# A change to a kernel

A Trainium2 kernel in raw Bass. Each change is traced through the code before it is run; then its result is given, and at the end why.

## The inputs

From the reference program:

~~~python
kernel_name = 'mk_vit_tower_cls_d1_tok_img256_r4_d1f86f'
~~~

The reference program's inputs, by name, type and shape:

~~~text
x: float32 [64, 64, 64, 1]
cls_tok: float32 [1, 1, 64]
L0_tok_p_w: float32 [3, 32]
L0_tok_p_b: float32 [32]
L0_tok_fw1: float32 [4, 32, 32, 12, 12, 2]
L0_tok_fw2: float32 [4, 32, 32, 12, 12, 2]
L0_tok_w_w: float32 [4, 32, 32]
L0_tok_w_b: float32 [4, 32]
L0_tok_bn_g: float32 [4, 32]
L0_tok_bn_b: float32 [4, 32]
L0_tok_q_w: float32 [32, 1]
L0_tok_q_b: float32 [1]
L0_attn_kln_weight: float32 [8, 1, 8]
L0_attn_kln_bias: float32 [8, 1, 8]
L0_attn_vln_weight: float32 [8, 1, 8]
L0_attn_vln_bias: float32 [8, 1, 8]
L0_ffn_router_w: float32 [8, 64]
L0_ffn_w1: float32 [8, 64, 64]
L0_ffn_b1: float32 [8, 64]
L0_ffn_w2: float32 [8, 64, 64]
L0_ffn_b2: float32 [8, 64]
~~~

## The kernel

This version passes the check below. Parts that the changes do not touch are left out, as marked.

~~~python
import numpy as np
import concourse.bass as bass
from concourse import mybir
from contextlib import ExitStack
BATCH, SIDE, CHANNELS, LAYERS = 64, 64, 32, 4
KX_HALF, KY = 12, 12
KX = 2 * KX_HALF
KYH = KY // 2
POSITIONS = SIDE * SIDE
SAMPLES = BATCH * POSITIONS
QUAD = 4
QUADS = BATCH // QUAD
FEATURE_ROWS = 3
PASSES = LAYERS - 1
# ... lines 15 to 19 left out
TOKENS = SIDE + 1
LN_EPS = 1e-5
SLOTS = BATCH // 2 + 1
GRID_LINE = np.linspace(0.0, 1.0, SIDE, dtype=np.float32)
GRID_SPREAD = float(np.mean((GRID_LINE.astype(np.float64) - 0.5) ** 2))
def transform_tables():
    kx = np.concatenate([np.arange(KX_HALF), [-KX_HALF], -np.arange(1, KX_HALF)]).astype(np.float64)
    ky = np.arange(KY, dtype=np.float64)
    pos = np.arange(SIDE, dtype=np.float64)
    ang = 2 * np.pi * np.outer(pos, ky) / SIDE
    fy = np.zeros((2, QUAD, 32, 2, KY, QUAD))
    for half in range(2):
        for j in range(QUAD):
            fy[half, j, :, 0, :, j] = np.cos(ang[half * 32:half * 32 + 32])
            fy[half, j, :, 1, :, j] = -np.sin(ang[half * 32:half * 32 + 32])
    fy = fy.reshape(2, 128, 96).transpose(1, 0, 2)
    fyt = np.zeros((QUAD, 32, 2, 32))
    for half in range(2):
        fyt[:, :, half, 0:KY] = np.cos(ang[half * 32:half * 32 + 32])
        fyt[:, :, half, KY:2 * KY] = -np.sin(ang[half * 32:half * 32 + 32])
    ang = 2 * np.pi * np.outer(pos, kx) / SIDE
    fx = np.zeros((2, SIDE, 2, KX))
    fx[0, :, 0], fx[1, :, 0] = np.cos(ang), np.sin(ang)
    fx[0, :, 1], fx[1, :, 1] = -np.sin(ang), np.cos(ang)
    fx2 = np.zeros((2, 4, 16, 2, 2, 2, 2, KX))
    for tile in range(4):
        for i in range(16):
            h, bb = tile // 2, tile % 2
            g, xx = i // 4, i % 4
            for layout, x in ((0, 16 * tile + i), (1, 16 * g + 8 * h + 4 * bb + xx)):
                for s in range(2):
                    fx2[layout, tile, i, s, :, s] = fx[:, x]
    fx2 = fx2.reshape(2, 128, 192).transpose(1, 0, 2)
    order = (np.arange(4)[:, None] + 4 * np.arange(16)[None, :]).reshape(-1)
    ang = 2 * np.pi * np.outer(kx, pos[order]) / SIDE
    ix = np.zeros((2, KX, 2, SIDE))
    ix[0, :, 0], ix[1, :, 0] = np.cos(ang), -np.sin(ang)
    ix[0, :, 1], ix[1, :, 1] = np.sin(ang), np.cos(ang)
    ix2 = np.zeros((128, 128))
# ... lines 59 to 69 stand in the diff
    grids[1] = GRID_LINE[None, :]
    p = np.arange(128)
    ident = np.eye(128, dtype=np.float32)
    average = (p[:, None] % 32 == p[None, :] % 32).astype(np.float32) / QUAD
    image_of = (p[:, None] // 32 == np.arange(32)[None, :]).astype(np.float32)
    split_rows = (p[:, None] % 64 == np.arange(32)[None, :]).astype(np.float32)
    head = np.arange(64) // HEAD_DIM
    heads = (head[:, None] == head[None, :]).astype(np.float32) / np.float32(TOKENS)
    heads = np.concatenate([heads, heads])
    sign = np.zeros((128, 1), np.float32)
    sign[0:32], sign[32:64] = 0.5, -0.5
    real = (p < 32).astype(np.float32)[:, None]
    ones = np.ones((128, 1), np.float32)
    line = np.tile(GRID_LINE - np.float32(0.5), (128, 1))
    picks = np.tile(np.repeat(np.eye(EXPERTS, dtype=np.float32), 64, axis=1), (3, 1))
    falling = np.tile(np.arange(EXPERTS, 0, -1, dtype=np.float32), (128, 1))
    return (grids.reshape(FEATURE_ROWS, POSITIONS),
            np.ascontiguousarray(np.concatenate([ident, average, image_of, heads, falling, split_rows, sign, real,
                                                 ones, line], axis=1)), picks)
def tower_kernel(nc, images, p_rows, p_cols, mode_w, conv_w, conv_t, layer_cols, q_cols, cls_tok, head_rows,
                 router_t, w1_t, b1_cols, w2_rows, b2_rows, fy_d, fx_d, fyt_d, fx2_d, ix_d, iy_d, grids_d, masks_d,
# ... lines 91 to 97 left out
    dram = lambda name, shape: nc.dram_tensor(name, shape, fp32, kind="Internal").ap()
    maps_d = dram("maps", [PASSES, QUADS, 128, POSITIONS])
    mixed_d = dram("mixed_modes", [2 * KX, KYH, CHANNELS, 2 * BATCH])
    half_d = dram("half_inverse", [KY * 2, 4, 16, BATCH * CHANNELS])
    proj_d = dram("projected_modes", [4, KY * KX_HALF * BATCH])
    line_d = dram("projected_half", [KY * 2, 4, 16, BATCH])
    tok_d = dram("token_maps", [BATCH, 8, 512])
    ctx = ExitStack()
    with ctx:
        def sem(name):
            return ctx.enter_context(nc.semaphore(name))
        def sems(name, n=2):
            return [sem(f"{name}{i}") for i in range(n)]
# ... lines 111 to 117 left out
        ps = ctx.enter_context(nc.psum_tensor("ps", [128, 8, 512], fp32))
        view = lambda at, n: arena[:, at:at + n]
        A_MODES = 0
        A_RING = A_MODES + BATCH * KY * KX_HALF
        A_OUT = A_RING + RING * 768
# ... lines 123 to 137 left out
        gtile = [t.rearrange("p (x n) -> p x n", x=16) for t in xhalf]
# ... lines 139 to 141 left out
        last_modes = view(A_G, KY * 768).rearrange("p (y n) -> p y n", y=KY)
        img = view(A_P, POSITIONS)
        first_map = view(A_OUT, POSITIONS)
        part = view(A_OUT + POSITIONS, 48 * CHANNELS).rearrange("p (k c) -> p k c", c=CHANNELS)
# ... lines 146 to 149 left out
        feats = [inputs_r[:, u * POSITIONS:(u + 1) * POSITIONS] for u in range(2)]
        exphigh, explow = small_r[:, 0:1024], small_r[:, 1024:2048]
        packed = view(A_RING, 2560)
        kx_last = view(A_RING + 2560, 768)
        x_last = view(A_RING, 768)
        g_last = view(A_RING + 3328, 1024).rearrange("p (x b) -> p x b", x=16)
        lines = view(A_RING, 2048)
        stream = [*h_out, *h_in, view(A_MODES, POSITIONS), view(A_MODES + POSITIONS, POSITIONS)]
        top = [A_SMALL]
        def take(n):
            top[0] += n
            return view(top[0] - n, n)
        fy = take(192).rearrange("p (h n) -> p h n", h=2)
        fx = take(48)
# ... lines 164 to 170 stand in the diff
        head_mask, falling, split_rows = masks[:, 288:352], masks[:, 352:360], masks[:, 360:392]
        sign, real, ones, line = masks[:, 392:393], masks[:, 393:394], masks[:, 394:395], masks[:, 395:459]
        conv_all = take(128 * (LAYERS + 1))
        wbd = [conv_all[:, 128 * l:128 * l + 128] for l in range(LAYERS)]
        wbd_t = conv_all[:, 128 * LAYERS:]
        lcols = [take(3) for _ in range(LAYERS)]
        qcols = take(2)
        p0, prow = take(32), take(32)
        pcol = take(4)
        prt = take(128)
        p0c, prc = take(32), take(32)
        sums_x2 = take(64)
        sums_oo, sums_ox = take(KY), take(KY)
        weighed = take(KY)
        gam = take(3)
        gam_all = take(6)
        by_x, by_y, junk_x, junk_y = (take(64) for _ in range(4))
        first_row, junk_row = take(64), take(64)
        cols2 = take(2)
        (x2_sum, m_sum, pair_sum, zero_sum, r1, r2, r3, mean, var, root, inv, t2, t4, qp, q4, qbias, eps_col,
         skip_sum, square_sum, unused, f1, f2, f3, f4) = (take(1) for _ in range(24))
        scale = [take(1) for _ in range(LAYERS)]
        shift = [take(1) for _ in range(LAYERS)]
        placed = take(124)
        mode_q = take(32)
        hrows = take(256)
# ... lines 197 to 199 left out
        layer_in = sem("layer_in")
        tables_in, late_in, zeroed, grids_in = sem("tables_in"), sem("late_in"), sem("zeroed"), sem("grids_in")
        img_turned, part_full, spect_full = sem("img_turned"), sem("part_full"), sem("spect_full")
        part_a, part_v, spect_a, spect_v = sem("part_a"), sem("part_v"), sem("spect_a"), sem("spect_v")
        exp_ready, prt_ready, prod_full, conv_exp = sem("exp_ready"), sem("prt_ready"), sem("prod_full"), sem("conv_exp")
        exp_high, exp_low = sem("exp_high"), sem("exp_low")
        squared, gam_ready, gam_full, gam_read = sem("squared"), sem("gam_ready"), sem("gam_full"), sem("gam_read")
        spread_full_0, spread_ev_0 = sem("first_full"), sems("first_ev")
        first_st = sem("first_st")
        f_in, f_high, f_low = sems("f_in"), sem("f_high"), sem("f_low")
        modes_st = sems("modes_st")
        w_in, signed = sems("w_in", RING), sem("signed")
        mix_full, mix_ev, mix_sq = sem("mix_full"), sem("mix_ev"), sem("mix_sq")
        x2_full, x2_ev = sem("x2_full"), sem("x2_ev")
        mix_st, kx_in = sems("mix_st"), sems("kx_in")
        ix_full, ix_ev, ix_st, ix_head = sem("ix_full"), sems("ix_ev"), sems("ix_st"), sem("ix_head")
        cols_ready, cols_full, var_ready, root_ready = (sem("cols_ready"), sem("cols_full"), sem("var_ready"),
                                                        sem("root_ready"))
        norm_ready = sem("norm_ready")
        ld = [sems("ld_a"), sems("ld_b")]
        g_in = sems("g_in")
        map_st = sems("map_st")
        a_full, a_free = sems("a_full"), sems("a_free")
        h_turned, y_full, y_turned = sem("h_turned"), sem("y_full"), sem("y_turned")
        xs_full, xs_ev = sem("xs_full"), sem("xs_ev")
        q_ready, q_full, q_read = sem("q_ready"), sem("q_full"), sem("q_read")
        z_ready = sem("z_ready")
        pm_full, pm_ev, pm_st = sem("pm_full"), sem("pm_ev"), sem("pm_st")
        kl_in, xl_full, xl_ev, xl_st, gl_in = sem("kl_in"), sem("xl_full"), sem("xl_ev"), sem("xl_st"), sem("gl_in")
        stream_in, fin_full = sems("stream_in", 6), sem("fin_full")
        bank_full, bank_ev, line_st = sem("bank_full"), sem("bank_ev"), sem("line_st")
        vchain = sem("vchain")
        COLS = SLOTS * DIM
        MAPS = (BATCH // 2) * DIM
        TCOLS = SLOTS * 128
        as_slots = lambda t: t.rearrange("p (s d) -> p s d", d=DIM)
        as_heads = lambda t: t.rearrange("p (g d) -> p g d", d=HEAD_DIM)
        top[0] = A_P
        h0, n1, dev, sq, kk, vk, hsum = (take(COLS) for _ in range(7))
        pick = take(256).bitcast(bf16)
        b2p = [take(DIM // 2).bitcast(bf16) for _ in range(3)]
        assert top[0] <= A_SMALL
        top[0] = 0
        n1t = take(TCOLS)
        hid = [n1t] + [take(TCOLS) for _ in range(EXPERTS // 2 - 1)]
        combt = take(TCOLS // 2).bitcast(bf16)
# ... lines 246 to 266 left out
        tok_in, cls_in = sem("tok_in"), sem("cls_in")
        ln_sum, ln_root = sem("ln_sum"), sem("ln_root")
        n1_ready, kv_ready = sem("n1_ready"), sem("kv_ready")
        n2_ready = sem("n2_ready")
        job_full = sems("job_full")
        job_ev = sems("job_ev")
        n2_high = sem("n2_high")
        parted = sem("parted")
        exp_out = sem("exp_out")
        spread_full, spread_ev = sem("spread_full"), sem("spread_ev")
        split_ready = sem("split_ready")
        out_ready = sem("out_ready")
        stored = sem("stored")
# ... lines 280 to 299 left out
        def sync_late_constants(sp):
            for i in range(2):
                rows = slice(64 * i, 64 * i + 64)
                sp.dma_start(router[rows], router_t).then_inc(tok_in, 16)
                sp.dma_start(w1[rows].rearrange("p (e f) -> p e f", e=EXPERTS), w1_t).then_inc(tok_in, 16)
# ... lines 305 to 324 left out
        def spans(a, n):
            return slice(a, a + n), slice(HEADS * a, HEADS * (a + n))
# ... lines 327 to 336 left out
        def scalar_tokens(act):
            def evac(k, dst, rows, width):
                wait_full(act, k)
                src = ps[0:rows, bank(k):bank(k) + 4, :].rearrange("p b n -> p (b n)")[:, 0:width]
# ... lines 341 to 355 left out
            def gelu(p):
                for i, (at, n) in enumerate(PARTS):
# ... lines 358 to 368 left out
        def tensor_tokens(pe):
            def begin(k):
                pe.wait_ge(job_ev[k % 2], k // 2)
            def cols(k, rows, width):
                return ps[rows, bank(k):bank(k) + 4, :].rearrange("p b n -> p (b n)")[:, 0:width]
            def turn(k, tiles, source, rows):
                begin(k)
                for i, t in enumerate(tiles):
                    last = nc.tensor.transpose(cols(k, rows, 2048)[:, 128 * i:128 * i + 128], source[:, t, :],
# ... lines 378 to 380 left out
            low, high = slice(0, 64), slice(64, 128)
# ... lines 382 to 384 left out
            for k, tiles in zip((J_N1T, J_N1T2, J_N1C), groups):
                turn(k, tiles, as_slots(n1), low)
# ... lines 387 to 391 left out
            for e, k in ((0, J_KV), (1, J_KV2)):
                begin(k)
                rows = slice(64 * e, 64 * e + 64)
                for t in range(BATCH // 2):
                    last = nc.tensor.matmul(cols(k, low, 2048)[:, 64 * t:64 * t + 64], k3[rows, t, :],
                                            v3[rows, t, :], start=True, stop=True)
                last.then_inc(job_full[k % 2], 1)
            for k, tiles in ((J_ATT, groups[0]), (J_ATT2, groups[1])):
                for e in range(2):
# ... lines 401 to 403 left out
                    for i, t in enumerate(tiles):
                        last = nc.tensor.matmul(cols(k, slice(64 * e, 64 * e + 64), 2048)[:, 64 * i:64 * i + 64],
# ... lines 406 to 419 left out
            for i, (k, tiles) in enumerate(zip((J_N2T, J_N2T2, J_N2C), groups)):
                pe.wait_ge(n2_ready, i + 1)
                begin(k)
                for j, t in enumerate(tiles):
                    for rows in (low, high):
                        last = nc.tensor.matmul(cols(k, rows, 2048)[:, 128 * j:128 * j + 128], as_slots(n2)[:, t, :],
# ... lines 426 to 431 left out
            for t in range(SLOTS):
                for i, part in enumerate((rth, rtl)):
                    last = nc.tensor.matmul(cols(J_LOG, slice(0, 128), 264)[:, 8 * t:8 * t + 8],
                                            n2r[:, 128 * t:128 * t + 128], part, start=(i == 0), stop=(i == 1))
            last.then_inc(job_full[J_LOG % 2], 1)
            def up(p):
                for i, (at, n) in enumerate(PARTS):
                    k = J_UP + 3 * p + i
                    begin(k)
                    for j, part in enumerate((w1h, w1l)):
                        for c in range(0, n, 512):
                            w = min(512, n - c)
                            last = nc.tensor.matmul(ps[:, bank(k) + c // 512, 0:w], part[:, 128 * p:128 * p + 128],
# ... lines 445 to 449 left out
            for i, tiles in enumerate(groups):
                turn(J_CT + i, tiles, comb3, slice(0, 24))
            for i in range(3):
                wait_evacuated(pe, J_CT + i)
            def second_layer(k, step, c, width, parts, first, last_one):
                weights, tokens = step
                for i, (at, n) in enumerate(parts):
# ... lines 457 to 464 left out
            for p in range(EXPERTS // 2):
                for j, (at, n) in enumerate(SPREAD):
# ... lines 467 to 475 left out
                    if j < 4:
                        if p == 0:
                            for i, bias in enumerate(biases):
# ... lines 479 to 486 left out
            for i, step in enumerate(biases + experts):
# ... lines 488 to 490 left out
            for c in range(16):
                last = nc.tensor.transpose(cols(J_OUT + 2, slice(0, 128), 2048)[:, 128 * c:128 * c + 128],
# ... lines 493 to 495 left out
            nc.tensor.transpose(cols(J_OUT + 3, slice(0, 128), 64), outt[0:64, 2048:2176], ident[0:64, 0:64])\
                .then_inc(job_full[(J_OUT + 3) % 2], 1)
        def vector_first_norms(dve, link, a, n, k):
            sl, hd = spans(a, n)
            at = slice(DIM * a, DIM * (a + n))
# ... lines 501 to 532 left out
        def vector_chain(dve, links):
# ... lines 534 to 537 left out
            for i, (a, n) in enumerate(NORMED):
# ... lines 539 to 544 left out
            dve.wait_ge(fin_full, QUADS)
# ... lines 546 to 561 left out
            def last_norm(i, a, n):
                x3, d3, q3 = (as_slots(t)[:, a:a + n, :] for t in (h1, dev, sq))
                at = slice(DIM * a, DIM * (a + n))
# ... lines 565 to 589 left out
            for i, (k, (at, n)) in enumerate(zip((J_N2T, J_N2T2, J_N2C), PARTS)):
# ... lines 591 to 643 left out
            for p in range(EXPERTS // 2):
                for j, (at, n) in enumerate(SPREAD):
# ... lines 646 to 654 left out
            for i in range(2):
                here = slice(1024 * i, 1024 * i + 1024)
# ... lines 657 to 661 left out
        def layout(l):
            return l % 2
        SETS = {}
        order = []
        for q in range(QUADS + 1):
            for h in range(2):
                if q < QUADS:
# ... lines 669 to 671 left out
        for i, key in enumerate(order):
# ... lines 673 to 676 left out
        def quad_of(l, q):
            return QUADS * l + q
        def slot_use(l, q):
            return QUADS // 2 * l + q // 2
        def mode_of(l, ky):
            return KY * l + ky
        def stores_before(l):
            return 16 * QUADS * l
        def mix_order(l):
            steps = []
            for p in range(KYH):
                steps += [("mix", 2 * p), ("mix", 2 * p + 1)]
                if p and l < PASSES and p < KYH - 1:
                    steps.append(("inverse", p - 1))
            if l < PASSES:
                steps += [("sums", 0), ("inverse", KYH - 2), ("norm", 0), ("inverse", KYH - 1)]
            else:
                steps += [("sums", 0), ("norm", 0)]
# ... lines 695 to 700 stand in the diff
        block = ctx.enter_context(nc.Block())
        @block.sync
        def _(sp):
            for dst, src in ((img[0:BATCH, :], images), (fy.rearrange("p h n -> p (h n)"), fy_d), (fx, fx_d),
                             (masks, masks_d), (p0, p_rows[0:1, :].broadcast_to([128, 32]))):
                sp.dma_start(dst, src).then_inc(tables_in, 16)
            for j in range(QUAD):
                sp.dma_start(pcol[32 * j:32 * j + 32, :], p_cols).then_inc(tables_in, 16)
            sp.wait_ge(zeroed, 4)
            for row in (BATCH, 96):
                sp.dma_start(img[row:row + FEATURE_ROWS, :], grids_d).then_inc(grids_in, 16)
            sp.dma_start(prow[BATCH:BATCH + FEATURE_ROWS, :], p_rows[1:4, :]).then_inc(grids_in, 16)
            def features(u):
                for row in (0, 64):
# ... lines 715 to 732 left out
            def store_columns(ky, a, b, done):
                sp.dma_start(half_d[2 * ky:2 * ky + 2].rearrange("r x g n -> (r x g) n")[:, a:b],
# ... lines 735 to 746 left out
                    sp.wait_ge(ix_full, 2 * mode_of(l, 2 * (p - 2) + 1) + 2)
                for h in range(2):
                    sp.dma_start(kxin[p % 2][64 * h:64 * h + 48].rearrange("k (o n) -> k o n", o=16),
                                 mixed_d[:, p, 16 * h:16 * h + 16, :]).then_inc(kx_in[p % 2], 16)
            def store_inverse(l, ky):
                for g in range(2):
                    sp.wait_ge(ix_ev[g], mode_of(l, ky) + 1)
                if ky < KY - 1:
                    store_columns(ky, 0, 2048, ix_st[ky % 2])
                else:
                    store_columns(ky, 0, HEAD, ix_head)
            def input_load(l, q, h):
                sp.dma_start(half(h_in[q % 2], h), maps_d[l - 1, q, :, 2048 * h:2048 * h + 2048])\
# ... lines 760 to 766 stand in the diff
                    store_modes(l, p)
# ... lines 768 to 775 stand in the diff
                            store_inverse(l, ky)
                for ky in (KY - 2, KY - 1):
                    store_inverse(l, ky)
                sp.wait_ge(ix_st[0], 16 * KYH * (l + 1))
                sp.wait_ge(ix_st[1], 16 * (KYH * (l + 1) - 1))
                sp.wait_ge(ix_head, 16 * (l + 1))
                g_load(0)
                store_columns(KY - 1, HEAD, 2048, ix_st[1])
                sp.wait_ge(ix_st[1], 16 * KYH * (l + 1))
                g_load(1)
            def layer_pass(l):
                for q in range(QUADS):
                    for h in range(2):
                        for pair in range(2):
                            sp.wait_ge(a_free[pair], set_of(l, "out", q, h) + 1)
                        if l < PASSES - 1 or q < QUADS - 2:
                            sp.dma_start(maps_d[l, q, :, 2048 * h:2048 * h + 2048], half(h_out[q % 2], h))\
# ... lines 793 to 798 stand in the diff
                mix(l)
                layer_pass(l)
            FIRST = (QUADS - 2, QUADS - 1)
            CONSUMED = [*FIRST, *range(QUADS - 2)]
            def stream_load(k):
                sp.dma_start(stream[k % 6], maps_d[PASSES - 1, CONSUMED[k]]).then_inc(stream_in[k % 6], 16)
            for s in range(2):
                sp.wait_ge(map_st[s], stores_before(PASSES) - 32)
            for pair in range(2):
                sp.wait_ge(a_full[pair], PER_PASS * PASSES)
            stream_load(2)
            stream_load(3)
            sp.wait_ge(x2_full, mode_of(LAYERS - 1, KY - 1) + 1)
            stream_load(4)
# ... lines 813 to 815 left out
            for k in range(6, QUADS):
                sp.wait_ge(fin_full, k - 5)
                stream_load(k)
            sp.wait_ge(fin_full, QUADS)
# ... lines 820 to 828 left out
            sync_tokens(sp)
        @block.gpsimd
        def _(pool):
            def weights(l, ky):
                pool.dma_start(ring[ky % RING].rearrange("p k n -> p (k n)"), mode_w[l, ky])\
                    .then_inc(w_in[ky % RING], 16)
            def negate(l, ky):
                pool.wait_ge(w_in[ky % RING], 16 * (KY // RING * l + ky // RING + 1))
                for m in range(2):
                    w = ring[ky % RING][64 * m + 32:64 * m + 64, :, 0:32]
                    nc.gpsimd.tensor_scalar(w, w, -1.0, None, ALU.mult).then_inc(signed, 1)
            pool.wait_ge(zeroed, 3)
            for l in range(LAYERS):
                for j in range(QUAD):
# ... lines 843 to 849 stand in the diff
            for j in range(QUAD):
                pool.dma_start(wbd_t[32 * j:32 * j + 32, 32 * j:32 * j + 32], conv_t).then_inc(layer_in, 16)
            pool.dma_start(hrows.rearrange("p (a d) -> p a d", a=4),
                           head_rows.unsqueeze(0).broadcast_to([128, 4, DIM])).then_inc(late_in, 16)
            for ky in range(RING):
                weights(0, ky)
            for s in range(2):
                pool.wait_ge(spread_ev_0[s], 4)
            for j in range(QUAD):
                for r in range(2):
                    for m in range(2):
                        at = 144 * (2 * r + m)
                        dst = modes_run[64 * m + 32 * r:64 * m + 32 * r + 32, 0:32]\
                            .rearrange("p (q j) t n -> p j q (t n)", j=QUAD)[:, j]
# ... lines 864 to 867 left out
            def place(l, batch):
                pool.wait_ge(xs_ev, 2 * quad_of(l, 4 * batch + 3) + 2)
                if batch == 0:
                    pool.wait_ge(x2_full, mode_of(l, KY - 1) + 1)
# ... lines 872 to 880 left out
            for l in range(LAYERS):
                for ky in range(KY):
                    pool.wait_ge(mix_full, mode_of(l, ky) + 1)
                    if ky + RING < KY:
# ... lines 885 to 887 left out
                    else:
                        if ky + RING == KY:
                            negate(l, KY - 1)
                        if l + 1 < LAYERS:
                            weights(l + 1, ky + RING - KY)
                if l + 1 < LAYERS:
                    for ky in range(RING):
                        negate(l + 1, ky)
                    for batch in range(QUADS // 4):
# ... lines 897 to 900 left out
                               packed[32 * k:32 * k + 4, 0:2048].rearrange("i (b n) -> i b n", n=512))\
                    .then_inc(pm_st, 16)
            pool.wait_ge(pm_ev, 2)
            for k in range(2):
                pool.dma_start(proj_d[:, 8192 + 512 * k:8704 + 512 * k], packed[32 * k:32 * k + 4, 2048:2560])\
                    .then_inc(pm_st, 16)
            pool.wait_ge(pm_st, 16 * 6)
            for i in range(4):
                m, ri = i // 2, i % 2
                row = 24 * ri + 12 * m
                pool.dma_start(kx_last[row:row + 12].rearrange("k (y b) -> k y b", b=BATCH),
                               proj_d[i].rearrange("(y k b) -> k y b", y=KY, k=KX_HALF)).then_inc(kl_in, 16)
            pool.wait_ge(xl_ev, 1)
            pool.dma_start(line_d.rearrange("(y r) x g b -> (r x g) y b", r=2),
# ... lines 915 to 921 stand in the diff
            act.wait_ge(zeroed, 5)
            nc.scalar.activation(inputs[0:BATCH, 0:POSITIONS], img[0:BATCH], ACT.Square, accum_out=square_sum[0:BATCH])\
                .then_inc(squared, 1)
            for h in range(2):
                act.wait_ge(part_full, h + 1)
                for ri in range(2):
                    src = ps[0:64, 2 * h:2 * h + 2, 0:384].rearrange("p b (c n) -> p n b c", c=4)
                    last = nc.scalar.copy(part[64 * ri:64 * ri + 64, :, 16 * h:16 * h + 16:2]
                                          .rearrange("p k (b c) -> p k b c", c=4), src[:, 48 * ri:48 * ri + 48])
                last.then_inc(part_a, 1)
            by_run = spect.rearrange("p (a t y k) -> p t y a k", a=4, t=2, y=KYH)
            def spect_part(copy, h):
                src = ps[:, 4 + h, 0:288].rearrange("p (y t a k) -> p t y a k", t=2, a=4, k=KX_HALF)
                for t in range(2):
# ... lines 936 to 942 left out
            for q in range(0, QUADS, 2):
# ... lines 944 to 952 left out
            def mixed_target(l, ky):
                if l < PASSES:
                    return mixed[ky // 2 % 2].rearrange("p (h k e b) -> p e h k b", h=2, e=2, b=BATCH)[:, ky % 2]
                return last_modes[:, ky].rearrange("p (h k b) -> p h k b", h=2, b=BATCH)
            def mix(l):
                for what, n in mix_order(l):
                    if what == "mix":
                        i = mode_of(l, n)
                        act.wait_ge(mix_full, i + 1)
                        if n >= 4 and l < PASSES:
# ... lines 963 to 965 left out
                        if n == 0 and 0 < l < PASSES:
                            for s in range(2):
                                act.wait_ge(map_st[s], stores_before(l))
                            act.wait_ge(h_turned, 2 * QUADS * l)
# ... lines 970 to 977 left out
                    elif what == "inverse":
# ... lines 979 to 984 left out
                    elif what == "norm":
                        act.wait_ge(var_ready, l + 1)
                        nc.scalar.activation(root, var, ACT.Sqrt, bias=eps_col).then_inc(root_ready, 1)
            def relu(l, q, h):
                if q >= 2:
                    act.wait_ge(map_st[q % 2], 32 * slot_use(l, q))
                    act.wait_ge(h_turned, 2 * quad_of(l, q - 2) + 2)
                for pair in range(2):
                    act.wait_ge(a_full[pair], set_of(l, "out", q, h) + 1)
# ... lines 994 to 996 left out
            def square(l, q, h):
                for pair in range(2):
                    act.wait_ge(a_full[pair], set_of(l, "next", q, h) + 1)
# ... lines 1000 to 1003 left out
            def modes_evac(l, q, b):
# ... lines 1005 to 1007 left out
                act.wait_ge(xs_full, 2 * quad_of(l, q) + b + 1)
# ... lines 1009 to 1011 left out
            for l in range(PASSES):
                mix(l)
                act.wait_ge(norm_ready, l + 1)
                for q in range(QUADS + 1):
                    if q < QUADS:
# ... lines 1017 to 1019 left out
                    if q < QUADS:
# ... lines 1021 to 1033 left out
            for g in range(4):
                act.wait_ge(bank_full, g + 1)
# ... lines 1036 to 1043 left out
        def _(pe):
# ... lines 1045 to 1047 left out
            for h in range(2):
                for d in range(8 * h, 8 * h + 8):
                    for yh in range(2):
                        last = nc.tensor.matmul(ps[:, d // 4, 96 * (d % 4):96 * (d % 4) + 96],
                                                blocks[:, yh, d], fy[:, yh, :], start=(yh == 0), stop=(yh == 1))
# ... lines 1053 to 1055 left out
            for ky in range(KY):
                last = nc.tensor.matmul(ps[:, 4 + ky // 6, 48 * (ky % 6):48 * (ky % 6) + 48],
                                        part[:, 4 * ky:4 * ky + 4, :].rearrange("p j c -> p (j c)"), fx,
# ... lines 1059 to 1074 left out
            for q in range(QUADS):
# ... lines 1076 to 1082 left out
            def mode_products(l, ky):
# ... lines 1084 to 1088 left out
                for turn in range(2):
                    for k in range(6):
                        for m in range(2):
                            bank_k = (turn + m) % 2
                            kk_ = 6 * bank_k + k
                            rows = slice(64 * m, 64 * m + 64)
                            last = nc.tensor.matmul(ps[rows, 2 * s + bank_k, 64 * k:64 * k + 64], w[rows, kk_, :],
                                                    modes[rows, :, t, y, kk_], start=True, stop=True)
                    if turn:
                        last.then_inc(mix_full, 1)
                    elif i:
                        pe.wait_ge(x2_ev, i)
                    for m in range(2):
                        b = (turn + m) % 2
                        rows = slice(64 * m, 64 * m + 64)
                        last = nc.tensor.matmul(ps[rows, 4 + b, 0:384].rearrange("p (k b) -> p b k", b=BATCH),
                                                wbd[l][rows, 64 * m:64 * m + 64],
                                                modes[rows, :, t, y, 6 * b:6 * b + 6],
                                                start=True, stop=True)
                last.then_inc(x2_full, 1)
            def inverse(l, p):
                pe.wait_ge(kx_in[p % 2], 32 * (KYH // 2 * l + p // 2 + 1))
                rows = kxin[p % 2].rearrange("k (o e b) -> k e o b", e=2, b=BATCH)
                for e in range(2):
                    i = mode_of(l, 2 * p + e)
                    for g in range(2):
                        pe.wait_ge(ix_ev[1 - g], i + g)
                        for h in range(2):
                            last = nc.tensor.matmul(ps[:, 6 + h, :], ix[64 * h:64 * h + 48, :],
                                                    rows[64 * h:64 * h + 48, e, :, 32 * g:32 * g + 32], start=True,
# ... lines 1119 to 1123 left out
            def mix(l):
# ... lines 1125 to 1128 left out
                else:
# ... lines 1130 to 1132 left out
                    pe.wait_ge(xs_ev, 2 * QUADS * l)
                for what, n in mix_order(l):
                    if what == "mix":
                        mode_products(l, n)
                    elif what == "inverse":
                        inverse(l, n)
                    elif what == "sums":
                        sums(l)
            def free_pair(l, kind, q, h, pair):
                if SETS[kind, q, h]:
                    pe.wait_ge(a_free[pair], set_of(l, kind, q, h))
                else:
                    pe.wait_ge(mix_sq, mode_of(l, KY - 1) + 1)
            def blocks32(w, source, h, pair, last_one):
                for x in range(4):
                    for r in (2 * pair, 2 * pair + 1):
                        rows = slice(32 * r, 32 * r + 32)
                        at = 2048 * h + 512 * x
                        last = nc.tensor.matmul(ps[32 * x:32 * x + 32, r, :], w[rows, 32 * r:32 * r + 32],
                                                source[rows, at:at + 512], start=True, stop=last_one)
                return last
            def out_set(l, q, h):
# ... lines 1155 to 1157 left out
                if l:
                    for pair in range(2):
                        free_pair(l, "out", q, h, pair)
                        blocks32(wbd[l], h_in[s], h, pair, False)
                else:
                    for pair in range(2):
                        free_pair(l, "out", q, h, pair)
                    if q in (0, 8) and h == 0:
                        pe.wait_ge(exp_low, 1)
                        pe.wait_ge(f_low, q // 8 + 1)
                    for i, w in enumerate((exphigh, explow)):
                        for g in range(4):
                            at = 1024 * g + 512 * h
                            nc.tensor.matmul(ps[:, g, :], w[:, 128 * (q % 8):128 * (q % 8) + 128],
# ... lines 1172 to 1190 stand in the diff
                    blocks32(wbd[l + 1], h_out[q % 2], h, pair, True).then_inc(a_full[pair], 1)
            def y_transform(l, q, yh):
                n = quad_of(l, q)
                pe.wait_ge(h_turned, 2 * n + 2)
                if n:
                    pe.wait_ge(xs_ev, 2 * n)
                    pe.wait_ge(y_turned, 2 * n)
                for x in range(4):
                    for r in range(4):
                        rows = slice(32 * r, 32 * r + 32)
                        here = turned[rows, 2048 * yh:2048 * yh + 2048]
                        if layout(l):
                            src = here.rearrange("p (h j e x c) -> p h e x j c", h=2, j=4, e=2, c=32)[:, x // 2, x % 2]
                        else:
                            src = here.rearrange("p (h g n) -> p g h n", h=2, g=4)[:, x]
                        last = nc.tensor.matmul(ps[32 * x:32 * x + 32, 4 + r, :], fyt[rows, yh, :], src,
# ... lines 1207 to 1209 left out
            def x_transform(l, q, b):
                pe.wait_ge(y_turned, 2 * quad_of(l, q) + 2)
                for y in range(3 * b, 3 * b + 3):
                    for r in range(2):
                        for t in range(2):
                            ky = 2 * y + t
                            at = 64 * (KY * r + ky)
                            last = nc.tensor.matmul(ps[64 * t:64 * t + 64, 4 + b, 96 * (y - 3 * b):96 * (y - 3 * b) + 96],
                                                    spectra[:, at:at + 64], fx2[:, layout(l), r, :], start=(r == 0),
                                                    stop=(r == 1))
                last.then_inc(xs_full, 1)
            for l in range(PASSES):
                mix(l)
                for q in range(QUADS + 1):
                    if q < QUADS:
# ... lines 1225 to 1229 left out
                    if q < QUADS:
# ... lines 1231 to 1252 left out
            CONSUMED = [QUADS - 2, QUADS - 1, *range(QUADS - 2)]
            for k, q in enumerate(CONSUMED):
                if k >= 2:
                    pe.wait_ge(stream_in[k % 6], 16 * ((k - 2) // 6 + 1 if k % 6 >= 2 else k // 6))
                for g in range(4):
                    for h in range(2):
                        at = 2048 * h + 512 * g
                        last = nc.tensor.matmul(ps[64 * h:64 * h + 64, g, :], placed[:, 60 - 4 * q:124 - 4 * q],
                                                stream[k % 6][:, at:at + 512], start=(k == 0), stop=False)
                last.then_inc(fin_full, 1)
                if k == 5:
                    pe.wait_ge(kl_in, 64)
                    pe.wait_ge(pm_ev, 2)
                    for b in range(2):
                        last = nc.tensor.matmul(ps[:, 5 + b, 0:384], ix[0:48, :], kx_last[0:48, 384 * b:384 * b + 384],
# ... lines 1268 to 1280 stand in the diff
            links = [0]
            def link(ins):
                links[0] += 1
                ins.then_inc(vchain, 1)
                dve.wait_ge(vchain, links[0])
            tt, ts, stt = nc.vector.tensor_tensor, nc.vector.tensor_scalar, nc.vector.scalar_tensor_tensor
            ttr = nc.vector.tensor_tensor_reduce
            nc.vector.memset(img[64:128, :], 0.0).then_inc(zeroed, 1)
            nc.vector.memset(prow, 0.0).then_inc(zeroed, 1)
            nc.vector.memset(conv_all, 0.0).then_inc(zeroed, 1)
            nc.vector.memset(prt, 0.0).then_inc(zeroed, 1)
            nc.vector.memset(eps_col, BN_EPS).then_inc(zeroed, 1)
            link(nc.vector.memset(placed, 0.0))
            link(nc.vector.memset(pair_sum, 0.0))
# ... lines 1295 to 1297 left out
            nc.vector.transpose(first_map.rearrange("p (h c x) -> p x h c", h=2, x=SIDE),
                                img.rearrange("p (x h y) -> p x h y", h=2, x=SIDE)).then_inc(img_turned, 1)
# ... lines 1300 to 1306 left out
            for h in range(2):
                dve.wait_ge(part_full, h + 1)
                for ri in range(2):
                    src = ps[64:128, 2 * h:2 * h + 2, 0:384].rearrange("p b (c n) -> p n b c", c=4)
                    last = nc.vector.tensor_copy(part[64 * ri:64 * ri + 64, :, 16 * h + 1:16 * h + 16:2]
                                                 .rearrange("p k (b c) -> p k b c", c=4), src[:, 48 * ri:48 * ri + 48])
                last.then_inc(part_v, 1)
            x3 = img[0:BATCH].rearrange("p (x y) -> p x y", y=SIDE)
# ... lines 1315 to 1340 left out
            for q in range(1, QUADS, 2):
# ... lines 1342 to 1364 left out
            def of_mode(l, ky):
                if l < PASSES:
                    return mixed[ky // 2 % 2].rearrange("p (h k e b) -> p e h k b", h=2, e=2, b=BATCH)[:, ky % 2]
                return last_modes[:, ky].rearrange("p (h k b) -> p h k b", h=2, b=BATCH)
            def mode_sums(l, ky):
# ... lines 1370 to 1373 left out
                if ky == 0:
                    buf = spectra if l < PASSES else turned
# ... lines 1376 to 1399 left out
            def norm_sums(l):
                dve.wait_ge(mix_sq, mode_of(l, KY - 1) + 1)
                dve.wait_ge(x2_ev, mode_of(l, KY - 1) + 1)
# ... lines 1403 to 1405 left out
                link(nc.vector.reduce_sum(r1, weighed[:, 1:KY], AX.X))
# ... lines 1407 to 1427 left out
            def mix(l):
                for what, n in mix_order(l):
# ... lines 1430 to 1433 left out
                    elif what == "inverse":
# ... lines 1435 to 1438 left out
                    elif what == "sums":
# ... lines 1440 to 1442 left out
            def turn_map(l, q, h):
                n = quad_of(l, q)
# ... lines 1445 to 1451 left out
            def turn_spectra(l, q):
                n = quad_of(l, q)
# ... lines 1454 to 1456 left out
                for e in range(2):
                    if layout(l):
# ... lines 1459 to 1464 left out
            for l in range(PASSES):
                mix(l)
                for q in range(QUADS + 1):
                    if q:
                        turn_spectra(l, q - 1)
                    if q < QUADS:
# ... lines 1471 to 1484 left out
INPUTS = ["images", "p_rows", "p_cols", "mode_w", "conv_w", "conv_t", "layer_cols", "q_cols", "cls_tok", "head_rows",
          "router_t", "w1_t", "b1_cols", "w2_rows", "b2_rows", "fy", "fx", "fyt", "fx2", "ix", "iy", "grids", "masks",
          "picks"]
def laid_out(x, cls_tok, L0_tok_p_w, L0_tok_p_b, L0_tok_fw1, L0_tok_fw2, L0_tok_w_w, L0_tok_w_b, L0_tok_bn_g,
# ... lines 1489 to 1491 left out
    p_rows = np.concatenate([a(L0_tok_p_w), a(L0_tok_p_b).reshape(1, -1)])
    falling = [0, *range(KX_HALF - 1, 0, -1)]
    f = np.stack([a(L0_tok_fw1), a(L0_tok_fw2)[:, :, :, falling]])
    f = f.transpose(1, 5, 0, 2, 4, 6, 3)
    mode_w = np.stack([f, f[:, :, :, :, :, ::-1]], axis=3).reshape(LAYERS, KY, 128, KX_HALF * 64)
    cols = np.stack([a(L0_tok_w_b), a(L0_tok_bn_g), a(L0_tok_bn_b)], axis=2)
    layer_cols = np.tile(cols, (1, QUAD, 1))
    q_cols = np.stack([np.tile(a(L0_tok_q_w)[:, 0], QUAD), np.tile(a(L0_tok_q_b), 128)], axis=1)
    head_rows = np.stack([a(v).reshape(-1) for v in
                          (L0_attn_kln_weight, L0_attn_kln_bias, L0_attn_vln_weight, L0_attn_vln_bias)])
    fy, fx, fyt, fx2, ix, iy = transform_tables()
    grids, masks, picks = shape_tables()
    return {
        "images": a(x).reshape(BATCH, POSITIONS), "p_rows": p_rows, "p_cols": p_rows.T, "mode_w": mode_w,
        "conv_w": a(L0_tok_w_w), "conv_t": a(L0_tok_w_w)[LAYERS - 1].T, "layer_cols": layer_cols, "q_cols": q_cols,
        "cls_tok": a(cls_tok).reshape(1, DIM),
        "head_rows": head_rows, "router_t": a(L0_ffn_router_w).T, "w1_t": a(L0_ffn_w1).transpose(1, 0, 2),
        "b1_cols": a(L0_ffn_b1).reshape(EXPERTS // 2, 128).T, "w2_rows": a(L0_ffn_w2).reshape(EXPERTS // 2, 128, DIM)
        .transpose(1, 0, 2), "b2_rows": a(L0_ffn_b2), "fy": fy, "fx": fx, "fyt": fyt, "fx2": fx2, "ix": ix, "iy": iy,
# ... lines 1511 to 1518 left out
        array = np.ascontiguousarray(laid[name])
# ... lines 1520 to 1525 left out
~~~

## The check

Each version is built for the chip and then run in the instruction-level simulator with its race detector on. The run must end, and the outputs must be finite and agree with the reference within bounds. A version can fail by a data race, a semaphore race, a deadlock, NaN or inf, wrong values, a read of memory that it has not written, or a refusal by the build. The simulator fills memory that was never written with NaN and refuses most reads of bytes that still belong to an earlier tile.

## Change 1, to the kernel above

~~~diff
--- before.py
+++ after.py
@@ -59,11 +59,12 @@
     ix2[0:48] = ix2[64:112] = (ix / SIDE).reshape(48, 128)
     ang = 2 * np.pi * np.outer(ky, pos) / SIDE
     weight = np.where(ky == 0, 1.0, 2.0)[:, None] / SIDE
-    iy = np.zeros((4, KY, 2, 4, SIDE))
-    for x in range(4):
-        iy[x, :, 0, x], iy[x, :, 1, x] = weight * np.cos(ang), -weight * np.sin(ang)
+    iy = np.zeros((2, 64, 2, SIDE))
+    for x in range(2):
+        rows = np.stack([weight * np.cos(ang), -weight * np.sin(ang)], axis=1).reshape(2 * KY, SIDE)
+        iy[:, 2 * KY * x:2 * KY * x + 2 * KY, x] = rows
     table = lambda a, rows: np.ascontiguousarray(a.reshape(rows, -1), dtype=np.float32)
-    return (table(fy, 128), table(fx, 128), table(fyt, 128), table(fx2, 128), table(ix2, 128), table(iy, 96))
+    return (table(fy, 128), table(fx, 128), table(fyt, 128), table(fx2, 128), table(ix2, 128), table(iy, 128))
 def shape_tables():
     grids = np.ones((FEATURE_ROWS, SIDE, SIDE), np.float32)
     grids[0] = GRID_LINE[:, None]
@@ -164,7 +165,7 @@
         fyt = take(64).rearrange("p (h n) -> p h n", h=2)
         fx2 = take(384).rearrange("p (l r n) -> p l r n", l=2, r=2)
         ix = take(128)
-        iy = take(256)
+        iy = take(128)
         MASKS = 128 + 128 + 32 + 64 + 8 + 32 + 3 + 64
         masks = take(MASKS)
         ident, average, image_of = masks[:, 0:128], masks[:, 128:256], masks[:, 256:288]
@@ -695,6 +696,10 @@
             return steps
         def staged(l, batch):
             return (1 if batch % 2 == 0 else 0) + 2 * l + batch // 2
+        def tile_rows(x):
+            at = 64 * (x // 2) + 24 * (x % 2)
+            return slice(at, at + 24)
+        TURNS = (((0, 0), (1, 1)), ((0, 2), (1, 3)), ((0, 1), (1, 0)), ((0, 3), (1, 2)))
         def inverse_evac(copy, ky, g):
             return copy(xhalf[ky % 2].rearrange("p (g b h o) -> p g h b o", g=2, h=2, o=16)[:, g],
                         ps[:, 6:8, :].rearrange("p h (o b) -> p h b o", o=16))
@@ -760,7 +765,7 @@
                   .then_inc(ld[q % 2][h], 16)
             def g_load(q):
                 for x in range(4):
-                    sp.dma_start(gtile[q % 2][24 * x:24 * x + 24], half_d[:, x, :, 128 * q:128 * q + 128])\
+                    sp.dma_start(gtile[q % 2][tile_rows(x)], half_d[:, x, :, 128 * q:128 * q + 128])\
                       .then_inc(g_in[q % 2], 16)
             def mix(l):
                 for p in range(KYH):
@@ -768,8 +773,6 @@
                     if p == 0 and l:
                         for q in range(2):
                             sp.wait_ge(map_st[q], stores_before(l))
-                            for h in range(2):
-                                input_load(l, q, h)
                     bring_back(l, p)
                     if p:
                         for ky in (2 * p - 2, 2 * p - 1):
@@ -793,6 +796,10 @@
                               .then_inc(map_st[q % 2], 16)
                         if l and q + 2 < QUADS:
                             input_load(l, q + 2, h)
+                        elif l + 1 < PASSES and q + 2 >= QUADS:
+                            if h == 0:
+                                sp.wait_ge(map_st[q % 2], stores_before(l) + 32)
+                            input_load(l + 1, q + 2 - QUADS, h)
                     if q + 2 < QUADS:
                         g_load(q + 2)
             for l in range(PASSES):
@@ -843,7 +850,7 @@
                     pool.dma_start(wbd[l][32 * j:32 * j + 32, 32 * j:32 * j + 32], conv_w[l]).then_inc(layer_in, 16)
                 if l == 0:
                     for dst, src in ((fyt.rearrange("p h n -> p (h n)"), fyt_d),
-                                     (fx2.rearrange("p l r n -> p (l r n)"), fx2_d), (ix, ix_d), (iy[0:96, :], iy_d),
+                                     (fx2.rearrange("p l r n -> p (l r n)"), fx2_d), (ix, ix_d), (iy, iy_d),
                                      (qcols, q_cols)):
                         pool.dma_start(dst, src).then_inc(layer_in, 16)
                 pool.dma_start(lcols[l], layer_cols[l]).then_inc(layer_in, 16)
@@ -915,7 +922,7 @@
                            x_last.rearrange("p (y b) -> p y b", b=BATCH)).then_inc(xl_st, 16)
             pool.wait_ge(xl_st, 16)
             for x in range(4):
-                pool.dma_start(g_last[24 * x:24 * x + 24], line_d[:, x]).then_inc(gl_in, 16)
+                pool.dma_start(g_last[tile_rows(x)], line_d[:, x]).then_inc(gl_in, 16)
         @block.scalar
         def _(act):
             act.wait_ge(tables_in, 16 * 9)
@@ -1172,19 +1179,21 @@
                                              feats[q // 8][:, at:at + 512], start=(i == 0), stop=False)
                 if h == 0:
                     pe.wait_ge(g_in[s], 64 * (slot_use(l, q) + 1))
-                for b in range(4):
+                for i, turn in enumerate(TURNS):
                     for n in range(2):
-                        if layout(l):
-                            for x in range(4):
-                                last = nc.tensor.matmul(ps[32 * x:32 * x + 32, b, 256 * n:256 * n + 256],
-                                                        gtile[s][0:96, 4 * x + 2 * h + n, 32 * b:32 * b + 32],
-                                                        iy[0:96, :], start=False, stop=(n == 1))
-                        else:
-                            last = nc.tensor.matmul(ps[:, b, 256 * n:256 * n + 256],
-                                                    gtile[s][0:96, 4 * b + 2 * h + n, :], iy[0:96, :], start=False,
-                                                    stop=(n == 1))
-                    if b % 2:
-                        last.then_inc(a_full[b // 2], 1)
+                        for half_x, b in turn:
+                            rows = slice(64 * half_x, 64 * half_x + 48)
+                            at = 256 * n + 128 * half_x
+                            if layout(l):
+                                for x in range(4):
+                                    last = nc.tensor.matmul(ps[32 * x:32 * x + 32, b, at:at + 128],
+                                                            gtile[s][rows, 4 * x + 2 * h + n, 32 * b:32 * b + 32],
+                                                            iy[rows, :], start=False, stop=(i >= 2))
+                            else:
+                                last = nc.tensor.matmul(ps[:, b, at:at + 128], gtile[s][rows, 4 * b + 2 * h + n, :],
+                                                        iy[rows, :], start=False, stop=(i >= 2))
+                    if i >= 2:
+                        last.then_inc(a_full[i - 2], 1)
             def next_set(l, q, h):
                 for pair in range(2):
                     free_pair(l, "next", q, h, pair)
@@ -1268,13 +1277,17 @@
                                                 start=True, stop=True)
                     last.then_inc(xl_full, 1)
             pe.wait_ge(gl_in, 64)
-            for g in range(4):
-                for h in range(2):
-                    for n in range(2):
-                        last = nc.tensor.matmul(ps[64 * h:64 * h + 64, g, 256 * n:256 * n + 256],
-                                                g_last[0:96, 4 * g + 2 * h + n, :], iy[0:96, :], start=False,
-                                                stop=(n == 1))
-                last.then_inc(bank_full, 1)
+            for i, turn in enumerate(TURNS):
+                for n in range(2):
+                    for half_x, g in turn:
+                        rows = slice(64 * half_x, 64 * half_x + 48)
+                        at = 256 * n + 128 * half_x
+                        for h in range(2):
+                            last = nc.tensor.matmul(ps[64 * h:64 * h + 64, g, at:at + 128],
+                                                    g_last[rows, 4 * g + 2 * h + n, :], iy[rows, :], start=False,
+                                                    stop=(i >= 2))
+                if i >= 2:
+                    last.then_inc(bank_full, 2)
             tensor_tokens(pe)
         @block.vector
         def _(dve):
~~~

### Trace

1. The hunks, in order.
- `iy` table: `[4,KY,2,4,SIDE]` (96 x 256) becomes `[2,64,2,SIDE]` (128 x 128).
- `iy = take(128)` instead of 256.
- New `tile_rows` and `TURNS`.
- `g_load` writes `gtile` rows through `tile_rows`; semaphore `g_in`.
- `mix` on sync loses `input_load(l, q, h)`. `layer_pass` gains `input_load(l + 1, q + 2 - QUADS, h)` at q = 14, 15, with a wait on `map_st`; buffers `h_in`, semaphores `ld`.
- The `iy` DMA takes all 128 rows.
- `g_last` is loaded through `tile_rows`; semaphore `gl_in`.
- `out_set`: K=48 matmuls in four turns over banks 0-3; semaphore `a_full`.
- Final product: the same turns; `bank_full` by 2, twice.

2. Table values. `rows` stacks two [12,64] arrays to [12,2,64], then [24,64], ordered (ky, ri). `half_d[:, x]` has the same order, since `store_columns` writes `half_d[2 * ky:2 * ky + 2]`. Tile x=0 lands on rows 0-23, x=1 on 24-47, x=2 on 64-87, x=3 on 88-111. For x=3, `iy` row 88+r is in half 1, block 1, so it fills local columns 64-127. With `at = 256 * n + 128`, output columns are 192-255 of the 256 group, equal to the old 64x+y. For x=0 they are 0-63. The values agree. Columns of the other x in the same half are zero rows of the table, so they add nothing.

3. Unwritten rows. `gtile` and `g_last` rows 48-63 and 112-127 are not loaded. `slice(64 * half_x, 64 * half_x + 48)` reads 0-47 and 64-111 only. Every read row is loaded, four DMAs of 16 give 64, and the waits remain `64 * (slot_use + 1)` and `gl_in` 64.

4. Does the wider `gtile` footprint (rows 96-111) meet an unfinished store of `xhalf`? `store_columns` covers r x g = 2*4*16 = 128 partitions. `g_load(0)` waits for `ix_st[0]` at 96(l+1), all six even stores. `g_load(1)` follows `ix_st[1]` at 96(l+1). Those waits, with the one on `ix_head` for the first columns of the last odd store, concern whole stores, so the added rows are covered.

5. Can the two row tiles meet in one bank? The Trainium skill's PSUM page says that TensorE writes from different row tiles into one bank x quadrant collide. First turn: half 0 to bank 0, half 1 to bank 1, n=0 then n=1. Second: banks 2 and 3. Third: half 0 to bank 1, half 1 to bank 0. Fourth: banks 3 and 2. Bank 1 changes row tile from turn 0 to turn 2 with all of turn 1 between them. Neighbouring instructions always name different banks. At the entry, `blocks32` ends on banks 2 and 3 and the turns start on 0 and 1; with l=0 the full-K products end on bank 3. No adjacent pair shares a bank across row tiles.

6. Accumulation. All new products have `start=False`, after a `start=True` product that set the bits over all 512 columns of each quadrant. Each column region gets exactly one product, so each adds once. `stop` is now true on i=2, 3 and both n; the flag does nothing to the bits on this chip. Whether the builder objects to a further `start=False` product after it is not printed.

7. Signals. In turn 2 the last product is (1,0), n=1, after (0,1); banks 0 and 1 are then complete. Turn 3 completes 2 and 3. Matmuls complete in program order, so `a_full[0]` and `a_full[1]` gain one per set as before. `bank_full` goes 0, 2, 4; scalar waits 1, 2, 3, 4, so g=0, 1 pass at 2 and g=2, 3 at 4. An increment of 2 from a compute instruction is unusual, since the overview speaks of 1, but no line printed refuses it.

8. The moved loads, semaphore side. For l=0, q=14, `map_st[0]` is awaited at 0+32; for l=1, at 256+32. Could in-flight stores blur this wait? Sync has already waited on `a_free` for set ("out",14,0), and scalar's `relu` for q=14 first waits `32 * slot_use(l,14)` = 256l+224. Both stores of q=0 are thereby landed. The q=15 case is alike. Each `ld` receives the same number and order of increments.

9. The moved loads for l=1. `input_load(2, 0, h)` overwrites `half(h_in[0], h)`. Its last reader is `blocks32(wbd[1], h_in[0], h, ...)` for q=14, columns 2048h to 2048h+2047. The two `a_free` waits for (14,h) come after that set. This closes for l=1.

10. The moved loads for l=0. Here no `out_set` reads `h_in`. It reads `feats[q // 8][:, at:at + 512]`, with `at = 1024 * g + 512 * h`, and `exphigh`, `explow`. `feats` is `inputs_r[:, 0:8192]`, precisely the size of the two `h_in` buffers. The placing lines (123-149) are partly left out. Do the two share bytes? Size of what the print shows to live in layer 0: modes 64*12*12 = 9216; ring 6*768 = 4608 (`g_last` ends at 4352 and 12 divides by RING); `h_out` 8192; `xhalf` 4096; `turned` 4096; `spectra` 1536 as `x_transform` reads it; `h_in` 8192; the printed small tables about 3256 columns. The sum is 43192 of the 53248 fp32 columns that about 208 KiB hold. About 10056 remain, even when `mixed` and `kxin` are laid over other buffers. `inputs_r` with `small_r` needs 8192 + 2048 = 10240 at 4 bytes. Separate storage for both does not fit at 4-byte width. `h_in` is idle in layer 0 in the old version, where its first load came in `mix(1)`, so it is the natural home. The element type is not printed, so this remains an inference.

11. The consequence, if `feats` lies on `h_in`. At l=0, q=15, h=0 sync waits `a_free` for (15,0) and loads `half(h_in[1], 0)`, columns 0-2047. PE for (15,1) still reads `feats[1]` at 512, 1536, 2560 and 3584; the first two ranges are inside 0-2047. Nothing orders the DMA after that product, since only (15,0) was awaited. Had `feats[1]` been on `h_in[0]`, q=14 already does it. The removed position was safe: `mix(1)` first waited for `map_st[q]` at 256, which comes after every out set of layer 0. The added `map_st` wait of 32 speaks only of DRAM stores of q=0, 1.

12. Neighbours. `mix(1)` keeps its `map_st` waits. Sync gains no wait that depends on a later load, so no cycle forms. Final matmul shapes are [48,64] by [48,128] into 64 partitions. With layout 1 they are [48,32] into quadrant starts 0, 32, 64, 96. Both are legal starts.

13. Weighing. The row-tile arithmetic, turns and counts hold. The riskiest access is the early load of `h_in` in layer 0, across the features still read until set (15,1). The space sum makes shared bytes likely but not proven. The forecast is a race between that DMA and the matmul operand read; otherwise the version would pass.

Verdict before the run: it fails with a data race (chance of passing: 42 in 100).

### Result

The version failed with a data race.

~~~text
PsumBankConflict: PSUM bank conflict (core 0): PE WRITE(ps) and the earlier PE WRITE(ps) both use PSUM bank 1, partitions 0-31, and nothing orders them: the earlier instruction is PE instruction #477 and engine PE is only synchronized with PE instructions through #465. PSUM collision: two Tensor Engine matmuls from different row tiles (stationary operands at SBUF partitions 64 and 0, tiling mode 64x128) write the same PSUM bank quadrant (partitions 0-127 and 0-127) without ordering. The PE array runs different row tiles of one tiling mode concurrently; on trn2 this is NRT error 1004 (PSUM_COLLISION) at 4 or more fp32 columns per matmul and silently wrong sums at 1-2 columns.
Prior Instruction I-3691 :  PE Matmult out=[dt.float32@ps_set+896:[[4096, 128], [1, 128]]] in=[dt.float32@arena_set+2743936:[[42280, 48], [1, 128]], dt.float32@arena_set+2732672:[[42280, 48], [1, 128]]] start_tensor_calc=False stop_tensor_calc=False tile_size=(64, 128) tile_position=(64, 0) 
Current Instruction I-3696 :  PE Matmult out=[dt.float32@ps_set+512:[[4096, 128], [1, 128]]] in=[dt.float32@arena_set+38016:[[42280, 48], [1, 128]], dt.float32@arena_set+26624:[[42280, 48], [1, 128]]] start_tensor_calc=False stop_tensor_calc=True tile_size=(64, 128) tile_position=(0, 0) 
~~~

## Trying a fix

The message names PE writes to bank 1. Offset 896 (I-3691, stationary partition 64) is turn 0, half 1, n=1; offset 512 (I-3696, partition 0) is turn 2, half 0, n=0. Four products of turn 1 stand between them, but the two are different row tiles of the 64x128 mode, which may run together, so step 5's distance orders nothing. The new `TURNS` loops set this off; the final product has the same slip. A repair needs PE to wait for turn 0's completion before turn 2, and turn 1's before turn 3, since each bank needs both halves. Step 11's race is likely real: beside the 42280-column arena only one further `inputs_r` buffer fits. Layer 0's moved loads should therefore follow the set with h=1.

~~~diff
--- before.py
+++ after.py
@@ -701,4 +701,5 @@
             return slice(at, at + 24)
         TURNS = (((0, 0), (1, 1)), ((0, 2), (1, 3)), ((0, 1), (1, 0)), ((0, 3), (1, 2)))
+        swapped, swaps = sems("swapped"), [0, 0]
         def inverse_evac(copy, ky, g):
             return copy(xhalf[ky % 2].rearrange("p (g b h o) -> p g h b o", g=2, h=2, o=16)[:, g],
@@ -800,5 +801,9 @@
                             if h == 0:
                                 sp.wait_ge(map_st[q % 2], stores_before(l) + 32)
-                            input_load(l + 1, q + 2 - QUADS, h)
+                            if l:
+                                input_load(l + 1, q + 2 - QUADS, h)
+                            elif h:
+                                for side in range(2):
+                                    input_load(1, q + 2 - QUADS, side)
                     if q + 2 < QUADS:
                         g_load(q + 2)
@@ -1181,4 +1186,6 @@
                     pe.wait_ge(g_in[s], 64 * (slot_use(l, q) + 1))
                 for i, turn in enumerate(TURNS):
+                    if i >= 2:
+                        pe.wait_ge(swapped[i - 2], swaps[i - 2])
                     for n in range(2):
                         for half_x, b in turn:
@@ -1195,4 +1202,7 @@
                     if i >= 2:
                         last.then_inc(a_full[i - 2], 1)
+                    else:
+                        swaps[i] += 1
+                        last.then_inc(swapped[i], 1)
             def next_set(l, q, h):
                 for pair in range(2):
@@ -1279,4 +1289,6 @@
             pe.wait_ge(gl_in, 64)
             for i, turn in enumerate(TURNS):
+                if i >= 2:
+                    pe.wait_ge(swapped[i - 2], swaps[i - 2])
                 for n in range(2):
                     for half_x, g in turn:
@@ -1289,4 +1301,7 @@
                 if i >= 2:
                     last.then_inc(bank_full, 2)
+                else:
+                    swaps[i] += 1
+                    last.then_inc(swapped[i], 1)
             tensor_tokens(pe)
         @block.vector
~~~

Turns 2 and 3 each wait for the turn that wrote their banks through the other row tile. Each of the two semaphores gains one per set, and its next increment follows the wait that counted the last, so no count races. Layer 0 loads both halves only after the last feature read. The risks are a left-out reader or layout of `h_in`, row-tile order at set boundaries, and the increment of 2 on `bank_full`. The printed order and counts favour a pass. Chance of passing: 73 in 100.

The patched version stopped with an error in the simulator.

~~~text
RuntimeError: I-3699: start=False matmul into ps outside an open accumulation group in that PSUM bank (none started, already stopped, or the data belongs to another group): missing start=True?
~~~

### A second try, on top of the first

The first conflict is gone: the run passes the write to bank 1 and stops three instruction numbers later, at a fault that the conflict hid. With one number for the new wait, I-3697 and I-3698 are turn 2's n=0 products into banks 1 and 0, and I-3699 is its n=1 product into bank 1. The change gives `stop=(i >= 2)` to both values of n. The n=0 product therefore closes the bank's accumulation group, and the n=1 product with `start=False` finds none open. The old loops stopped only at n=1. The repair has to stop only on a bank's last column group, in turns 2 and 3. All three matmuls of the change, both layouts and the final product, carry the slip and are mended.

~~~diff
--- before.py
+++ after.py
@@ -1196,8 +1196,9 @@
                                     last = nc.tensor.matmul(ps[32 * x:32 * x + 32, b, at:at + 128],
                                                             gtile[s][rows, 4 * x + 2 * h + n, 32 * b:32 * b + 32],
-                                                            iy[rows, :], start=False, stop=(i >= 2))
+                                                            iy[rows, :], start=False,
+                                                            stop=(i >= 2 and n == 1))
                             else:
                                 last = nc.tensor.matmul(ps[:, b, at:at + 128], gtile[s][rows, 4 * b + 2 * h + n, :],
-                                                        iy[rows, :], start=False, stop=(i >= 2))
+                                                        iy[rows, :], start=False, stop=(i >= 2 and n == 1))
                     if i >= 2:
                         last.then_inc(a_full[i - 2], 1)
@@ -1298,5 +1299,5 @@
                             last = nc.tensor.matmul(ps[64 * h:64 * h + 64, g, at:at + 128],
                                                     g_last[rows, 4 * g + 2 * h + n, :], iy[rows, :], start=False,
-                                                    stop=(i >= 2))
+                                                    stop=(i >= 2 and n == 1))
                 if i >= 2:
                     last.then_inc(bank_full, 2)
~~~

Each bank now stays open through both earlier turns and the n=0 product, and its n=1 product closes it. In layout 1 and in the final product the n=1 stop still falls once per column tile, after that tile's n=0 product, as in the old loops. The sums and semaphore counts do not change. What remains is a later fault not yet reached, such as row tiles at a set boundary or another use of `h_in`; the traced orders make a pass likely. Chance of passing: 77 in 100.

The patched version passed the check.

The run confirms the ordering between turns and the `stop` on the last column group. The patched version was not run on a chip. The waits cure the row-tile fault and give up overlap between turns 0 and 2, and between 1 and 3. The layer 0 load deferral guesses at left-out placing lines and was never tested alone. The first try's "only after the last feature read" is false for q=14: its loads are issued before the q=15 sets, which still read `feats[1]`, so they rely on `feats[1]` not lying on `h_in[0]`. It gives up the early h=0 load, perhaps needlessly at q=14. "One number for the new wait" is assumed.

## Why change 1 failed

The rule that decides the case is on the Trainium skill's PSUM page: different row tiles may not access one bank at the same time, and software must synchronize them. Before the change the K=96 products had no such pair.

The second fault has its own rule in the check: here a product with `start=False` needs an open accumulation group, and a `stop` closes it. The old `stop=(n == 1)` kept to that.

The page records error 1004 or wrong sums for overlapping pairs. It also says that matmuls start and complete in program order. Whether four intervening matmuls already keep this pair apart on a chip is not run, so harm is unclear. For the early `stop`, the page says that the flag has no observable effect on hardware. The second patch therefore only meets the simulator's group rule; of the two faults reported, the one that can matter on a chip is mended by the first patch's waits.

The trace in hindsight. The forecast was right, but by a wrong cause: it blamed a DMA over the features. Step 5 decided it wrongly. "No adjacent pair shares a bank across row tiles" is no closure, because the rule needs a wait or an explicit drain. Its "Neighbouring instructions always name different banks" fails in layout 1, where four neighbours share `b`, and in the final product, where two share `g`. Step 13's claim that the turns hold falls too; its counts stand.

Step 6 found the other fault's place and left it open: it noted that `stop` is true for both n and that an objection to a further `start=False` product was not ruled out. The simulator objects.

Step 10's "About 10056 remain" is unsupported: the message shows an arena row of 42280 columns, below its own sum of 43192, so some of the counted buffers overlap or lie outside the arena. Beside an arena of 42280 columns, 10968 of the step's 53248 remain, enough for its 10240 only if `h_in` lies inside the arena, so "Separate storage for both does not fit at 4-byte width" holds if `h_in` lies outside. Nor does the first try's remark that only one further `inputs_r` buffer fits make sharing likely by itself, since `h_in` could lie in the arena. Both rested on left-out placing lines.

Step 11's race was neither shown nor excluded by a run. The patched version avoids it by loading in layer 0 only after the h=1 set, so its pass does not settle whether the buffers overlap.

To carry over. When matmuls are split into row tiles, list for each PSUM bank and quadrant every change of row tile within one tiling mode, not only adjacent ones, and find the completion wait or explicit drain between the two writes. Then check that `stop` falls only on the last product of each accumulation group, counted by bank and by the partitions written.
